# A change to a kernel

A Trainium2 kernel in raw Bass. Each change is traced through the code before it is run; then its result is given, and at the end why.

## The inputs

From the reference program:

~~~python
kernel_name = 'mk_recurrent_d2_jaxref_r4_c12e85'
~~~

The reference program's inputs, by name, type and shape:

~~~text
L0_attn_x: float32 [8, 512, 256]
L0_attn_Wq: float32 [256, 256]
L0_attn_Wk: float32 [256, 256]
L0_attn_Wv: float32 [256, 256]
L0_attn_norm_w: float32 [8, 32]
L0_attn_Wo: float32 [256, 256]
L0_attn_bo: float32 [256]
L0_attn_diff_weight: float32 []
L0_ffn_w_route: float32 [8, 256]
L0_ffn_compress: float32 [16, 256]
L0_ffn_routed: float32 [8, 256, 16]
L1_attn_W_in: float32 [3072, 256]
L1_attn_b_in: float32 [3072]
L1_attn_k_dist_emb: float32 [11, 64]
L1_attn_v_dist_emb: float32 [11, 64]
L1_attn_W_out: float32 [256, 1024]
L1_attn_b_out: float32 [256]
L1_ffn_theta: float32 [256, 256]
L1_ffn_phi: float32 [256, 256]
L1_ffn_theta_noise: float32 [256, 256]
L1_ffn_phi_noise: float32 [256, 256]
~~~

## The kernel

This version passes the check below. Parts that the changes do not touch are left out, as marked.

~~~python
from contextlib import ExitStack
import numpy as np
import concourse.bass as bass
from concourse import mybir
F32 = mybir.dt.float32
F32R = mybir.dt.float32r
I32 = mybir.dt.int32
ALU = mybir.AluOpType
ACT = mybir.ActivationFunctionType
X = mybir.AxisListType.X
P = 128
B, S, E = 8, 512, 256
KC = E // P
QT = S // P
# ... lines 15 to 18 left out
HG = 4
HALF = 4
UNITS = 16
NE, R = 8, 16
WCAT = E + NE + R
# ... lines 24 to 26 left out
PAIRS = 2
SUMS = PAIRS * HALF
# ... lines 29 to 35 left out
H1 = 16
D1 = 64
HP = H1 // 2
NREL = 8
NS = 64
NT1 = S // NS
TOK = NS * B
TT = TOK // P
BLK = 32
# ... lines 45 to 48 left out
def wait(eng, sem, value):
    if not (isinstance(value, int) and value <= 0):
        eng.wait_ge(sem, value)
def stand_alone(eng, passed):
    eng.sem_inc(passed, 1)
def over_batches(eng, body, before=1, after=1):
# ... lines 55 to 77 left out
def layer0_jobs(b):
    nxt = not (isinstance(b, int) and b >= B - 1)
    prv = not (isinstance(b, int) and b < 1)
    jobs = []
    for slot, (kind, shift, k) in zip(SLOTS, JOBS):
        by_half = kind in ("PROJ", "M")
# ... lines 84 to 97 stand in the diff
ROOM = 16384
class Shared:
    def __init__(self, nc, ctx):
        def sb(name, shape, dt=F32):
            return ctx.enter_context(nc.sbuf_tensor(name, shape, dt))
        def rooms(*shapes):
            parts, at = [], 0
            for shape in shapes:
                size = int(np.prod(shape))
                part = room[:, at:at + size]
                names = "abc"[:len(shape)]
                if len(shape) > 1:
                    part = part.rearrange(f"p ({' '.join(names)}) -> p {' '.join(names)}",
                                          **{n: d for n, d in zip(names[:-1], shape[:-1])})
                parts.append(part)
                at += size
            assert at == ROOM
            return parts
# ... lines 116 to 132 stand in the diff
        self.bqkv = sb("bqkv", [P, 3 * HP])
        self.apart = sb("apart", [P, BLK])
        self.own = sb("own", [P, NREL])
# ... lines 136 to 153 stand in the diff
        self.g_psum = ctx.enter_context(nc.semaphore("g_psum1"))
        self.g_ok = ctx.enter_context(nc.semaphore("g_ok1"))
        self.sin_ok = ctx.enter_context(nc.semaphore("sin_ok1"))
        self.cs_high = ctx.enter_context(nc.semaphore("cs_high1"))
        self.x_load = ctx.enter_context(nc.semaphore("x_load1"))
        self.x1_stored_even = ctx.enter_context(nc.semaphore("x1_stored_even"))
        self.x1_stored_odd = ctx.enter_context(nc.semaphore("x1_stored_odd"))
# ... lines 161 to 187 stand in the diff
    def less_turns(self, dve, step):
        a, op = step // 8, step % 8
        ang, turns = self.ang[a], self.turns[a]
        if step == 0:
            dve.wait_ge(self.theta_load, 16 * self.THETA_LOADS)
# ... lines 193 to 196 left out
        if op == 1:
            dve.tensor_scalar(turns, ang, float(1 / (2 * np.pi)), ROUND, ALU.mult, ALU.add).then_inc(self.trig, 1)
        if op == 2:
            dve.tensor_scalar(turns, turns, ROUND, None, ALU.subtract).then_inc(self.trig, 1)
        if 3 <= op < 6:
            dve.scalar_tensor_tensor(ang, turns, -TWO_PI[op - 3], ang, op0=ALU.mult, op1=ALU.add).then_inc(self.trig, 1)
        if op == 6:
# ... lines 204 to 214 stand in the diff
            return ctx.enter_context(nc.sbuf_tensor(name, shape, dt))
        def bank(name):
            return ctx.enter_context(nc.psum_tensor(name, [P, 512], F32))
# ... lines 218 to 224 stand in the diff
        routed = sb("routed", [P, E])
        bo = sb("bo", [P, E])
# ... lines 227 to 230 left out
        mhalf = sb("mhalf", [P, QT])
        xb, xn = shared.xb, shared.xn
# ... lines 233 to 241 stand in the diff
        negmax = sb("negmax", [P, 2, HG, QT])
        mh, ml = sb("mh", [HG * QT, P], F32R), sb("ml", [HG * QT, P], F32R)
# ... lines 244 to 246 left out
        at = shared.at
# ... lines 248 to 251 left out
        ot = sb("ot", [P, KC, S])
# ... lines 253 to 255 left out
        th, sg = sb("th", [P, QT, E]), sb("sg", [P, 2, QT, E])
# ... lines 257 to 259 left out
        xr, x1o = sb("xr", [P, QT, E]), sb("x1o", [P, 2, E])
# ... lines 261 to 263 left out
        d_bank = bank("d_bank")
# ... lines 265 to 270 left out
        m.w_load = sem("w_load0")
# ... lines 272 to 280 left out
        m.xt_psum = sem("xt_psum0")
        m.xt_high = sem("xt_high0")
        m.xt_low = sem("xt_low0")
        m.xt_sum = sem("xt_sum0")
# ... lines 285 to 287 left out
        m.parked = sem("parked0")
        m.stacked = sem("stacked0")
        m.v_psum = sem("v_psum0")
# ... lines 291 to 300 left out
        m.a_done = sem("a_done0")
        m.d_done = sem("d_done0")
        m.a_evac = sem("a_evac0")
        m.d_evac = sem("d_evac0")
        m.td_psum = sem("td_psum0")
# ... lines 306 to 313 left out
        m.ot_evac = sem("ot_evac0")
        m.prod_ok = sem("prod_ok0")
        m.ones = sem("ones0")
# ... lines 317 to 324 left out
        m.zt_evac = sem("zt_evac0")
# ... lines 326 to 338 left out
        def x1_tile(b, t):
            return shared.q2[:, t, :] if isinstance(b, int) and b >= B - 1 else x1o[:, t % 2, :]
# ... lines 341 to 347 stand in the diff
        PARKS, FILLS = 16 * 6, 16 * 4
        block = ctx.enter_context(nc.Block())
        @block.sync
        def _(sp):
            sp.dma_start(xb[:, :, :], io["x"][0].rearrange("(t p) c -> p t c", p=P)).then_inc(m.x_load, 16)
# ... lines 353 to 396 left out
            sp.wait_ge(m.ones, HALF)
            load_x(1)
            for i in range(3):
                park_parts(i)
                if i == 2:
# ... lines 402 to 416 stand in the diff
                            if not (isinstance(b, int) and b >= B - 2):
# ... lines 418 to 423 stand in the diff
                        store_x1(i, 0)
                if isinstance(b, int) and b >= B - 1:
                    store_x1(b - 1, 1)
                if not (isinstance(b, int) and b < 1):
                    store_x1(b - 1, 2)
                    store_x1(b - 1, 3)
# ... lines 430 to 437 left out
                return out
            over_batches(sp, body, 2, 2)
# ... lines 440 to 446 stand in the diff
                store_x1(B - 1, t)
            sp.wait_ge(shared.x1_stored_even, 16 * (QT // 2) * (B - 1))
# ... lines 449 to 453 left out
        def _(pe):
            pe.wait_ge(m.w_load, 16 * LOADS)
            def job(kind, i, k, bank):
# ... lines 457 to 480 left out
                if kind == "TD":
                    pe.wait_ge(m.d_evac, i + 1)
                    for t in range(QT):
                        mm = pe.transpose(bank[:, t * P:(t + 1) * P], dt_[:, t * P:(t + 1) * P], ident[:, :])
                    mm.then_inc(m.td_psum, 1)
                if kind == "TA":
                    pe.wait_ge(m.a_evac, HALF * (i + 1))
                    for hf in range(HALF):
                        mm = pe.transpose(bank[:, hf * P:(hf + 1) * P], at[:, hf, k * P:(k + 1) * P], ident[:, :])
                    mm.then_inc(m.ta_psum, 1)
                if kind == "OT":
                    pe.wait_ge(m.o_ok, B - 1 + QT if isinstance(i, int) and i >= B - 1 else i + 1)
# ... lines 493 to 498 stand in the diff
                        mm = pe.transpose(bank[:, t * P:(t + 1) * P], z[:, t, :, :].rearrange("p e r -> p (e r)"),
                                          ident[:, :])
                    mm.then_inc(m.zt_psum, 1)
# ... lines 502 to 618 left out
            wait(pe, *drained(*prev))
            pe.wait_ge(m.max_done, B * HALF * UNITS)
            pe.wait_ge(m.exp_done, B * HALF * UNITS)
# ... lines 622 to 638 stand in the diff
                job(kind, i, k, last_banks[n % len(last_banks)])
        @block.scalar
        def _(act):
            act.wait_ge(m.w_load, 16 * LOADS)
            act.activation(wqk_h[:, :, :, :], wqk, ACT.Copy).then_inc(m.wsplit, 1)
# ... lines 644 to 651 left out
            def side(kind, i, k, bank=misc):
# ... lines 653 to 672 left out
                if kind == "DEV":
                    act.wait_ge(m.d_done, SUMS * (i + 1))
                    wait(act, m.td_psum, i)
                    act.activation(dt_[:, :], d_bank[:, :], ACT.Copy).then_inc(m.d_evac, 1)
                if kind == "SQ":
# ... lines 678 to 681 left out
                    act.activation(th[:, k, :], o[:, k, :], ACT.Square, accum_out=ss[:, k:k + 1]).then_inc(m.ss_ok, 1)
                if kind == "OT":
# ... lines 684 to 689 stand in the diff
                if kind == "WF":
# ... lines 691 to 693 left out
                    act.activation(th[:, k, :], bank[:, E:2 * E], ACT.Tanh).then_inc(m.tanh_ok, 1)
# ... lines 695 to 697 left out
            def normalise(b, tiles):
                act.wait_ge(m.nmr_ok, b + 1)
                wait(act, m.xt_psum, KC * b)
                for t in tiles:
                    act.activation(xn[:, t, :], xb[:, t, :], ACT.Identity, scale=rstd[:, t:t + 1],
                                   bias=nmr[:, t:t + 1]).then_inc(m.xn_ok, 1)
            def values_out(y, hf):
                act.wait_ge(m.a_done, 4 * (y + 1))
                if hf % 2:
# ... lines 707 to 715 stand in the diff
            act.wait_ge(m.fold, 5)
            def body(b):
                first = isinstance(b, int) and b < 1
                jobs = layer0_jobs(b)
                for hf in range(HALF):
                    for w in range(UNITS):
                        exp_tile(b, hf, w)
                        if w == EVAC_STEP:
                            if hf == 1:
                                wait(act, m.ta_psum, QT * b)
                            if hf or not first:
                                values_out(HALF * b + hf - 1, (hf - 1) % HALF)
                        if (hf, w) in NORMS and not (isinstance(b, int) and b >= B - 1):
                            normalise(b + 1, (NORMS.index((hf, w)),))
                        if (hf, w) == DEVAC and not first:
# ... lines 731 to 757 stand in the diff
            dve.memset(shared.halfpi[:, :], float(np.pi / 2)).then_inc(shared.consts, 1)
            def norm_stats(b, tiles):
                dve.wait_ge(m.x_load, 16 * (b + 1))
                for t in tiles:
                    dve.bn_stats(stat[:, t, :], xb[:, t, :]).then_inc(m.stats, 1)
# ... lines 763 to 877 left out
            def body(b):
                first = isinstance(b, int) and b < 1
                last = isinstance(b, int) and b >= B - 1
                jobs = layer0_jobs(b)
                for hf in range(HALF):
                    for w in range(UNITS):
                        ahead = hf * UNITS + w + LEAD
                        if not (last and ahead >= HALF * UNITS):
                            max_tile(HALF * UNITS * b + ahead, ahead % UNITS, ahead // UNITS % 2)
                        if not (isinstance(b, int) and b >= B - 2):
                            for n in range(2):
                                if (hf, w) == STATS[n]:
                                    norm_stats(b + 2, (2 * n, 2 * n + 1))
                            if (hf, w) == NORM_ENDS:
# ... lines 892 to 910 stand in the diff
        def _(pool):
            def rstd_of(b):
# ... lines 913 to 915 left out
                pool.tensor_scalar(negm[:, :], mv[:, :, 0], -1.0, None, ALU.mult).then_inc(m.negm_ok, 1)
# ... lines 917 to 1015 left out
    for hp in range(HP):
# ... lines 1017 to 1026 left out
def layer1(nc, io, shared, x1_dram, out):
    with ExitStack() as ctx:
        def sb(name, shape, dt=F32):
            return ctx.enter_context(nc.sbuf_tensor(name, shape, dt))
        def banks(name, n=1):
            return ctx.enter_context(nc.psum_tensor(name, [P, n, 512], F32))
        def sem(name):
            return ctx.enter_context(nc.semaphore(name))
        win_h, win_l = shared.win_h, shared.win_l
        cs_h, cs_l = shared.cs_h, sb("cs_l", [P, KC, 2 * E], F32R)
# ... lines 1037 to 1059 stand in the diff
        pd = sb("pd", [P, TT, H1, NREL])
# ... lines 1061 to 1067 stand in the diff
        o_ps = banks("o_ps", 2)
# ... lines 1069 to 1081 stand in the diff
        m.aggr = sem("aggr1")
        m.veps_ok = sem("veps_ok1")
        m.rstd_ok = sem("rstd_ok1")
# ... lines 1085 to 1090 stand in the diff
        m.r_flip = sem("r_flip1")
        m.r_sum = sem("r_sum1")
        m.rm_ok = sem("rm_ok1")
        m.v_psum = sem("v_psum1")
# ... lines 1095 to 1133 left out
        def drained(kind, i, k):
            return {"V": (m.v_ok, 2 * TT * i + k + 1), "Q": (m.qk_ok, 2 * HP * i + 2 * k + 1),
                    "K": (m.qk_ok, 2 * HP * i + 2 * k + 2), "F": (m.sq_ok, TT * i + k + 1),
                    "W": (m.so_ok, TT * i + W_DONE.get(k, 0)), "R": (m.r_evac, i + 1), "XT": (m.xt_low, KC * i + k + 1),
                    "PD": (m.pdt_ok, i + 1)}[kind]
# ... lines 1139 to 1145 stand in the diff
            def rows(i):
                return x1_dram.rearrange("n s c -> (n s) c").rearrange("(i t p) c -> i p t c", t=TT, p=P)[i]
            def load_x(i):
                wait(sp, m.xn_ok, i)
                stand_alone(sp, m.sp_passed)
                sp.dma_start(xb[:, :, :], rows(i)).then_inc(m.x_load, 16)
            sp.dma_start(bout[:, :], io["bout"].partition_broadcast(P)).then_inc(m.bout_load, 16)
            def body(i):
                wait(sp, m.x2_ok, TT * i)
                stand_alone(sp, m.sp_passed)
                sp.dma_start(xr[:, :, :], rows(i)).then_inc(m.xr_load, 16)
                if not (isinstance(i, int) and i >= NT1 - 1):
                    load_x(i + 1)
                if isinstance(i, int) and i == 0:
                    sp.wait_ge(shared.x1_stored_even, 16 * (B * QT // 2 - 1))
                    sp.wait_ge(shared.x1_stored_odd, 16 * (B * QT // 2))
                o_rows = out.rearrange("n s c -> (n s) c").rearrange("(i t p) c -> i t p c", t=TT, p=P)
                for t in range(TT):
                    sp.wait_ge(m.x2_ok, TT * i + t + 1)
                    stand_alone(sp, m.sp_passed)
                    sp.dma_start(o_rows[i, W_ORDER[t]], so[:, t % 2, :]).then_inc(m.stored[t % 2], 16)
            over_batches(sp, body)
            for stored in m.stored:
                sp.wait_ge(stored, 16 * NT1 * TT // 2)
        @block.tensor
        def _(pe):
# ... lines 1172 to 1178 stand in the diff
                    for a, b in ((w_h, x_h), (w_h, x_l), (w_l, x_h)):
                        mm = pe.matmul(dst, a(kc), b(kc), start=(n == 0), stop=(n == 3 * KC - 1))
                        n += 1
                mm.then_inc(inc, 1)
            def transposes(i, kc, bank=misc):
# ... lines 1184 to 1186 left out
                for t in range(TT):
                    mm = pe.transpose(bank[:, t * P:(t + 1) * P], xn[:, t, kc * P:(kc + 1) * P], ident[:, :])
                mm.then_inc(m.xt_psum, 1)
                if bank is misc:
                    prev_misc[0] = ("XT", i, kc)
            def free_pr(i, kind, k):
                n = through_pr.index((kind, k))
                if n >= 2:
                    wait(pe, *drained(through_pr[n - 2][0], i, through_pr[n - 2][1]))
# ... lines 1196 to 1227 stand in the diff
                    if isinstance(i, int) and i == 0 and (kind, k) == ("F", 0):
# ... lines 1229 to 1242 stand in the diff
                              lambda kc: xt_h[:, kc, k * P:(k + 1) * P], lambda kc: xt_l[:, kc, k * P:(k + 1) * P],
                              lambda kc: cs_h[:, kc, :], lambda kc: cs_l[:, kc, :], m.f_psum)
                    if kind == "S":
# ... lines 1246 to 1300 left out
        def _(act):
# ... lines 1302 to 1306 left out
            for a in range(2):
                act.activation(cs_h[:, :, E * a:E * (a + 1)], cs[a], ACT.Copy).then_inc(m.cs_high, 1)
            def transposed(i, kc, bank=misc):
                act.wait_ge(m.xt_psum, KC * i + kc + 1)
                if kc == 0:
                    wait(act, m.qk_psum, 2 * HP * i)
# ... lines 1313 to 1324 stand in the diff
                act.activation(ex[:, k % 2, :, :, :], sc[:, k % 2, :, :, :], ACT.Exp, scale=D1 ** -0.5).then_inc(m.ex_ok, 1)
            def body(i):
                last = isinstance(i, int) and i >= NT1 - 1
                for kind, k in steps:
                    if isinstance(i, int) and i == 0 and (kind, k) == ("Q", 0):
                        act.wait_ge(m.g_psum, 3)
                        act.activation(ud[:, :], fin[:, 0:E], ACT.Copy).then_inc(m.g_ok, 1)
# ... lines 1332 to 1375 left out
        def _(dve):
# ... lines 1377 to 1464 left out
            def distances(i):
                dve.wait_ge(m.p15_sum, 2 * NREL * (i + 1))
                wait(dve, m.pd_psum, i)
                by_head = pd[:, :, :, :].rearrange("p t h r -> p h t r")
                dve.tensor_copy(by_head[:, :, :, 0:1], p15[:, :, :, NREL - 1:NREL]).then_inc(m.pd_ok, 1)
                dve.tensor_tensor(by_head[:, :, :, 1:], p15[:, :, :, NREL:], p15[:, :, :, NREL - 2::-1], ALU.add).then_inc(m.pd_ok, 1)
            def read_output(i, n):
# ... lines 1472 to 1479 left out
                dve.tensor_tensor(so[:, n % 2, :], bank[:, 0:E], bout[:, :], ALU.add).then_inc(m.so_ok, 1)
            def gate_output(i, n):
                t = W_ORDER[n]
                dve.wait_ge(m.so_ok, TT * i + n + 1)
                dve.scalar_tensor_tensor(so[:, n % 2, :], so[:, n % 2, :], 0.5, q2[:, t, :], op0=ALU.mult,
                                         op1=ALU.mult).then_inc(m.sg_ok, 1)
                dve.wait_ge(m.sg_ok, TT * i + n + 1)
                if n == 0:
# ... lines 1488 to 1497 stand in the diff
            dve.wait_ge(m.cs_high, 2)
            for a in range(2):
# ... lines 1500 to 1506 stand in the diff
                key_distances(i)
                for half in range(2):
                    for s in range(NREL):
                        own_keys(i, half, s)
# ... lines 1511 to 1541 left out
        def _(pool):
# ... lines 1543 to 1554 left out
            def less_maximum(i, k):
                pool.wait_ge(m.mx_ok, HP * i + k + 1)
                pool.tensor_tensor(sc[:, k % 2, :, :, :], sc[:, k % 2, :, :, :],
                                   mx[:, k % 2, :, :].unsqueeze(3).to_broadcast([P, 2, TT, BLK]),
                                   ALU.subtract).then_inc(m.sub_ok, 1)
            def weigh(i, k):
                pool.wait_ge(m.rc_ok, HP * i + k + 1)
                pool.tensor_tensor(ex[:, k % 2, :, :, :], ex[:, k % 2, :, :, :],
# ... lines 1563 to 1570 stand in the diff
                for g in range(4):
                    if g % 2 == 0:
                        pool.wait_ge(m.r_sum, NREL * (2 * i + g // 2 + 1))
                    heads = slice(4 * g, 4 * (g + 1))
                    pool.tensor_tensor(
                        rm[:, heads, :, :].rearrange("p h t (n s) -> p (h t) n s", n=4),
                        rt[:, heads, :, :].rearrange("p h t s -> p (h t) s").unsqueeze(2).to_broadcast([P, 4 * TT, 4, NREL]),
                        apart[:, :].rearrange("p (n s) -> p n s", n=4).unsqueeze(1).to_broadcast([P, 4 * TT, 4, NREL]),
                        ALU.add).then_inc(m.rm_ok, 1)
                wait(pool, m.pd_ok, 2 * i)
                stand_alone(pool, m.pool_passed)
                pool.memset(p15[:, :, :, :], 0.0).then_inc(m.p15_zero, 1)
                for k in range(HP):
                    if k >= 1:
                        weigh(i, k - 1)
                    less_maximum(i, k)
                    if k == 2 and not last:
                        rstd_of(i + 1)
                weigh(i, HP - 1)
                for t in range(TT):
                    pool.wait_ge(m.sq_ok, TT * i + t + 1)
                    if t == 0:
                        wait(pool, m.x2_ok, TT * i)
                    pool.tensor_tensor(q2[:, t, :], sq[:, t % 2, 0:E], sq[:, t % 2, E:2 * E], ALU.add).then_inc(m.q2_ok, 1)
# ... lines 1595 to 1597 left out
    kdx = np.zeros((2, D1, 2, NREL), np.float32)
    vdx = np.zeros((2, D1, HP, H1, NREL), np.float32)
    for h in range(2):
        kdx[h, :, h, :] = kd.T
        for hp in range(HP):
# ... lines 1603 to 1643 left out
        shared = Shared(nc, ctx)
# ... lines 1645 to 1651 left out
    arrays, io = {}, []
# ... lines 1653 to 1661 left out
~~~

## The check

Each version is built for the chip and then run in the instruction-level simulator with its race detector on. The run must end, and the outputs must be finite and agree with the reference within bounds. A version can fail by a data race, a semaphore race, a deadlock, NaN or inf, wrong values, a read of memory that it has not written, or a refusal by the build. The simulator fills memory that was never written with NaN and refuses most reads of bytes that still belong to an earlier tile.

## Change 1, to the kernel above

~~~diff
--- before.py
+++ after.py
@@ -84,14 +84,18 @@
         if (shift < 0 and not prv) or (shift >= (4 if by_half else 1) and not nxt):
             continue
         jobs.append((slot, kind, HALF * b + shift if by_half else b + shift, k))
-    return jobs
+    return jobs if nxt else sorted(jobs + list(LAST_SLOTS))
 FIRST_JOBS = [("XT", 0, 0), ("XT", 0, 1), ("PROJ", 0, 0), ("PROJ", 1, 0), ("V", 0, 0), ("V", 0, 1),
               ("PROJ", 2, 0), ("M", 0, 0)]
 LAST_JOBS = [("ZT", B - 1, 0), ("TA", B - 1, 0), ("TA", B - 1, 1), ("TD", B - 1, 0), ("TA", B - 1, 2), ("TA", B - 1, 3),
              ("OT", B - 1, 0), ("OT", B - 1, 1)] + [("WF", B - 1, t) for t in range(QT)]
-TRIG = tuple((1, w) for w in (0, 1, 2, 3, 4, 8, 9, 10)) + tuple((2, w) for w in (0, 1, 2, 3, 8, 9, 10))
-WIN_PIECES = 8
-WIN_BATCHES = (1, B - 2)
+TRIG = ((2, 9), (2, 10), (2, 11), (2, 12), (3, 0), (3, 1), (3, 2), (3, 3), (3, 4), (3, 7), (3, 9), (3, 11), (3, 12),
+        (3, 13), (3, 14))
+PARTS = (2, 0, 1)
+HIGH = ((1, 10), (1, 12), (2, 4), (2, 8), (3, 2), (3, 6))
+LOW = ((2, 6), (2, 7), (2, 13), (2, 14), (3, 8), (3, 10))
+KDB = (2, 8)
+LAST_SLOTS = (((2, 9), "GK", B - 1, 0), ((2, 13), "BETA", B - 1, 0))
 TWO_PI = (6.28125, 0.0019350051879882812, 3.019916050561733e-07)
 ROUND = 1.5 * 2.0 ** 23
 PI_BELOW = 3.1415925
@@ -116,17 +120,22 @@
         room_at = -(-nc.sbuf_base // 32) * 32
         room = sb("room", [P, ROOM])
         sb("stacks", [P, 2 * HALF * HG // 2 * S])
-        assert nc.sbuf_base == room_at + 4 * (ROOM + 2 * HALF * HG // 2 * S)
+        sb("spent", [P, KC * 3 * H1 * D1])
+        stacks_at = room_at + 4 * ROOM
+        spent_at = stacks_at + 4 * 2 * HALF * HG // 2 * S
+        assert nc.sbuf_base == spent_at + 4 * KC * 3 * H1 * D1
         def at(name, shape, dt, offset):
             return nc.alloc_sbuf_tensor_at(name, shape, dt, offset=offset)[(slice(None),) * len(shape)]
         self.probs, self.sums, self.at, self.xb, self.xn = rooms(
             (4, HG, S), (2, HG, S), (HALF, S), (QT, E), (QT, E))
-        self.low, self.ot, self.q2, self.th, self.wout, self.sq, self.kt = rooms(
+        low, self.ot, self.q2, self.th, self.wout, self.sq, self.kt = rooms(
             (KC * 3 * H1 * D1,), (HP, TOK), (TT, E), (TT, E), (HP, E), (2, 2 * E), (2, TOK))
-        self.wqn = self.ot[:, 0:4, :].rearrange("p a b -> p (a b)").rearrange("p (h c) -> p h c", h=HP)
+        self.pt = [low[:, i * KC * 2 * E:(i + 1) * KC * 2 * E].rearrange("p (h t k) -> p h t k", h=2, t=TT) for i in range(2)]
+        self.xn1, self.xr1, self.xt1 = [low[:, i * KC * 2 * E:(i + 1) * KC * 2 * E] for i in range(2, 5)]
         self.vdx = self.ot[:, 4:6, :].rearrange("p a b -> p (a b)").rearrange("p (h c) -> p h c", h=HP)
-        self.kdb = self.ot[:, 6, 0:HP * 2 * NREL].rearrange("p (h c) -> p h c", h=HP)
-        self.ones = self.ot[:, 7, 0:P]
+        self.wqn, self.ones = sb("wqn", [P, HP, E]), sb("ones", [P, P])
+        self.kdb = sb("kdb", [P, HP, 2 * NREL])
+        self.beta = sb("beta", [P, H1, NREL])
         halves = [part[:, i, :].rearrange("p (k n) -> p k n", k=KC) for part in (self.sq, self.kt) for i in range(2)]
         self.ang, self.turns = halves[0::2], halves[1::2]
         self.ident = sb("ident", [P, P])
@@ -136,18 +145,26 @@
         self.kdx = sb("kdx", [P, 2, NREL])
         self.win = sb("win", [P, KC, 3 * H1 * D1])
         self.work = self.win[:, :, :].rearrange("p k n -> p (k n)")
-        wide = KC * 3 * H1 * D1
-        stacks_at = room_at + 4 * ROOM
         slot = 4 * HG // 2 * S
         self.qst = [at(f"qst{i}", [P, HG // 2, S], F32R, stacks_at + 2 * i * slot) for i in range(HALF)]
         self.kst = [at(f"kst{i}", [P, HG // 2, S], F32R, stacks_at + (2 * i + 1) * slot) for i in range(HALF)]
-        assert 4 * wide == 2 * (HALF - 1) * slot
-        self.win_l = at("win_l", [P, KC, 3 * H1 * D1], F32R, room_at)
-        self.win_h = at("win_h", [P, KC, 3 * H1 * D1], F32R, stacks_at)
-        self.cs_h = at("cs_h", [P, KC, 2 * E], F32R, stacks_at + 4 * wide)
-        self.xb1 = at("xb1", [P, TT, E], F32, stacks_at + 4 * (wide + 2 * KC * E))
+        part = 4 * KC * H1 * D1
+        assert part == 2 * slot
+        self.win_h, self.win_l = [None] * 3, [None] * 3
+        for n, p in enumerate(PARTS):
+            self.win_h[p] = at(f"win_h{p}", [P, KC, H1 * D1], F32R, stacks_at + n * part)
+            self.win_l[p] = at(f"win_l{p}", [P, KC, H1 * D1], F32R, spent_at + n * part)
+        self.cs_h = at("cs_h", [P, KC, 2 * E], F32R, stacks_at + 3 * part)
+        self.xb1 = at("xb1", [P, TT, E], F32, stacks_at + 3 * part + 4 * 2 * KC * E)
+        self.xt = at("xt", [P, KC, S], F32, spent_at)
+        self.xt_h, self.xt_l = [at(name, [P, KC, S], F32R, spent_at + (i + 1) * 4 * KC * S)
+                                for i, name in enumerate(("xt_h", "xt_l"))]
+        self.wqk_h, self.wqk_l = [at(name, [P, KC, HALF, P], F32R, spent_at + (i + 3) * 4 * KC * S)
+                                  for i, name in enumerate(("wqk_h", "wqk_l"))]
+        self.qk_h, self.qk_l = [at(name, [P, S], F32R, spent_at + (i + 10) * 4 * S) for i, name in enumerate(("qk_h", "qk_l"))]
         self.gk = sb("gk", [P, KC, H1, NREL])
         self.halfpi = sb("halfpi", [P, 1])
+        self.kdb_ok = ctx.enter_context(nc.semaphore("kdb_ok1"))
         self.consts = ctx.enter_context(nc.semaphore("consts1"))
         self.w_high = ctx.enter_context(nc.semaphore("w_high1"))
         self.w_low = ctx.enter_context(nc.semaphore("w_low1"))
@@ -161,27 +178,26 @@
         self.x1_stored_first = ctx.enter_context(nc.semaphore("x1_stored_first"))
         self.k_load = ctx.enter_context(nc.semaphore("k_load1"))
         self.w_load = ctx.enter_context(nc.semaphore("w_load1"))
-        self.b_load = ctx.enter_context(nc.semaphore("b_load1"))
+        self.u_load = ctx.enter_context(nc.semaphore("u_load1"))
         self.theta_load = ctx.enter_context(nc.semaphore("theta_load1"))
         self.trig = ctx.enter_context(nc.semaphore("trig1"))
-    B_LOADS, K_LOADS, THETA_LOADS = 3, 4, 4
-    def load_weights(self, sp, io, n):
-        cols = slice(n * 3 * H1 * D1 // WIN_PIECES, (n + 1) * 3 * H1 * D1 // WIN_PIECES)
-        sp.dma_start(self.win[:, :, cols],
-                     io["win"].rearrange("(k p) n -> p k n", p=P)[:, :, cols]).then_inc(self.w_load, 16)
-    def load_angles(self, sp, io):
+    K_LOADS, U_LOADS, THETA_LOADS = 6, 2, 4
+    def load_weights(self, sp, io):
+        for part in PARTS:
+            for k in range(KC):
+                cols = slice(part * H1 * D1, (part + 1) * H1 * D1)
+                sp.dma_start(self.win[:, k, cols], io["win"][k * P:(k + 1) * P, cols]).then_inc(self.w_load, 16)
+    def load_small(self, sp, io):
+        for dst, src in ((self.kdx[:, :, :], io["kdx"]), (self.bqkv[:, :], io["bqkv"]), (self.ones[:, :], io["ones"]),
+                         (self.apart[:, :], io["apart"]), (self.own[:, :], io["own"]),
+                         (self.wqn[:, :, :], io["wqn"].rearrange("(h p) c -> p h c", p=P))):
+            sp.dma_start(dst, src).then_inc(self.k_load, 16)
         for dst, name in ((self.ang[0], "theta"), (self.turns[0], "theta_noise"), (self.ang[1], "phi"),
                           (self.turns[1], "phi_noise")):
             sp.dma_start(dst, io[name].rearrange("(k p) n -> p k n", p=P)).then_inc(self.theta_load, 16)
-        for dst, src in ((self.kdx[:, :, :], io["kdx"]), (self.bqkv[:, :], io["bqkv"]),
-                         (self.apart[:, :], io["apart"]), (self.own[:, :], io["own"])):
-            sp.dma_start(dst, src).then_inc(self.k_load, 16)
-    def load_first(self, sp, io):
-        sp.dma_start(self.wqn, io["wqn"].rearrange("(h p) c -> p h c", p=P)).then_inc(self.b_load, 16)
     def load_last(self, sp, io):
-        for dst, src in ((self.ones, io["ones"]), (self.vdx, io["vdx"]),
-                         (self.wout, io["wout"].rearrange("(h p) c -> p h c", p=P))):
-            sp.dma_start(dst, src).then_inc(self.k_load, 16)
+        for dst, src in ((self.vdx, io["vdx"]), (self.wout, io["wout"].rearrange("(h p) c -> p h c", p=P))):
+            sp.dma_start(dst, src).then_inc(self.u_load, 16)
     def load_tokens(self, sp, x1_dram):
         sp.dma_start(self.xb1, x1_dram.rearrange("n s c -> (n s) c").rearrange("(i t p) c -> i p t c", t=TT, p=P)[0]
                      ).then_inc(self.x_load, 16)
@@ -204,11 +220,22 @@
             dve.tensor_scalar(ang, ang, PI_BELOW, -PI_BELOW, ALU.min, ALU.max).then_inc(self.trig, 1)
         if op == 7:
             dve.scalar_tensor_tensor(turns, ang, -1.0, ang, op0=ALU.mult, op1=ALU.max).then_inc(self.trig, 1)
-    def low_weights(self, dve, n, part):
+    def high_weights(self, act, n):
+        if n == 0:
+            act.wait_ge(self.w_load, 16 * 3 * KC)
+        part, k = PARTS[n // KC], n % KC
+        act.activation(self.win_h[part][:, k, :], self.win[:, k, part * H1 * D1:(part + 1) * H1 * D1],
+                       ACT.Copy).then_inc(self.w_high, 1)
+    def low_weights(self, dve, n):
         dve.wait_ge(self.w_high, n + 1)
-        cols = slice(part * H1 * D1, (part + 1) * H1 * D1)
-        dve.tensor_tensor(self.win_l[:, :, cols], self.win[:, :, cols],
-                          self.win_h[:, :, cols].bitcast(F32), ALU.subtract).then_inc(self.w_low, 1)
+        part, k = PARTS[n // KC], n % KC
+        dve.tensor_tensor(self.win_l[part][:, k, :], self.win[:, k, part * H1 * D1:(part + 1) * H1 * D1],
+                          self.win_h[part][:, k, :].bitcast(F32), ALU.subtract).then_inc(self.w_low, 1)
+    def scaled_distances(self, dve):
+        dve.wait_ge(self.k_load, 16 * self.K_LOADS)
+        for hp in range(HP):
+            dve.tensor_scalar(self.kdb[:, hp, :], self.kdx[:, :, :].rearrange("p a b -> p (a b)"), self.bqkv[:, hp:hp + 1],
+                              None, ALU.mult).then_inc(self.kdb_ok, 1)
 def layer0(nc, io, io1, shared, x1_dram):
     with ExitStack() as ctx:
         def sb(name, shape, dt=F32):
@@ -218,7 +245,7 @@
         def sem(name):
             return ctx.enter_context(nc.semaphore(name))
         ident = shared.ident
-        wqk_h, wqk_l = sb("wqk_h", [P, KC, HALF, P], F32R), sb("wqk_l", [P, KC, HALF, P], F32R)
+        wqk_h, wqk_l = shared.wqk_h, shared.wqk_l
         wcat = sb("wcat", [P, KC, WCAT])
         wo = sb("wo", [P, KC, E])
         normw = sb("normw", [P, KC])
@@ -233,9 +260,7 @@
         stat, mv = sb("stat", [P, QT, 6]), sb("mv", [P, QT, 2])
         veps, rstd = sb("veps", [P, QT]), sb("rstd", [P, QT])
         negm, nmr = sb("negm", [P, QT]), sb("nmr", [P, QT])
-        xt = sb("xt", [P, KC, S])
-        xt_h, xt_l = sb("xt_h", [P, KC, S], F32R), sb("xt_l", [P, KC, S], F32R)
-        qk_h, qk_l = sb("qk_h", [P, S], F32R), sb("qk_l", [P, S], F32R)
+        xt, xt_h, xt_l, qk_h, qk_l = shared.xt, shared.xt_h, shared.xt_l, shared.qk_h, shared.qk_l
         qst, kst = shared.qst, shared.kst
         v = sb("v", [P, QT, E])
         lc = sb("lc", [P, QT, NE + R])
@@ -341,7 +366,7 @@
         def drained(kind, i, k):
             return {"XT": (m.xt_low, KC * i + k + 1), "PROJ": (m.qk_low, i + 1), "V": (m.lc_ok, QT * i + k + 1),
                     "M": (m.m_low, i + 1), "TD": (m.recip_ok, i + 1), "TA": (m.an_ok, QT * i + k + 1),
-                    "GK": (shared.g_ok, 1), "OT": (m.ot_evac, KC * i + k + 1), "ZT": (m.zt_evac, i + 1),
+                    "GK": (shared.g_ok, 1), "BETA": (shared.g_ok, 2), "OT": (m.ot_evac, KC * i + k + 1), "ZT": (m.zt_evac, i + 1),
                     "WF": (m.wf_gate, QT * i + k + 1)}[kind]
         LOADS = 10
         GATES = 17
@@ -402,15 +427,10 @@
                     place_max(0, 0)
                 fill_stacks(i, i)
             def body(b):
-                if isinstance(b, int) and b >= B - 1:
-                    sp.wait_ge(m.xt_psum, KC * B)
-                    shared.load_angles(sp, io1)
                 for hf, v_, kind, i, k in slots(b):
                     if kind == "PROJ":
                         park_parts(i)
                         fill_stacks(i, k)
-                        if isinstance(b, int) and b in WIN_BATCHES:
-                            shared.load_weights(sp, io1, HALF * WIN_BATCHES.index(b) + hf)
                     if kind == "M":
                         place_max(i, k)
                         if hf == 0:
@@ -418,6 +438,11 @@
                                 load_x(b + 2)
                             if not (isinstance(b, int) and b < 1):
                                 load_residual(b - 1)
+                            if isinstance(b, int) and b >= B - 1:
+                                shared.load_weights(sp, io1)
+                        if hf == 1 and isinstance(b, int) and b >= B - 1:
+                            sp.wait_ge(m.xt_psum, KC * B)
+                            shared.load_small(sp, io1)
                         if hf == 3 and not (isinstance(b, int) and b < 1):
                             store_x1(b - 1, 1)
                     if (kind, k) == ("WF", 1):
@@ -440,7 +465,6 @@
             load_residual(B - 1)
             sp.wait_ge(m.a_done, 16 * B)
             sp.wait_ge(m.d_done, SUMS * B)
-            shared.load_first(sp, io1)
             sp.wait_ge(m.ta_psum, QT * B)
             shared.load_last(sp, io1)
             for t in range(2):
@@ -493,6 +517,20 @@
                     for t in range(QT):
                         mm = pe.transpose(bank[:, t * P:(t + 1) * P], o[:, t, k * P:(k + 1) * P], ident[:, :])
                     mm.then_inc(m.ot_psum, 1)
+                if kind == "GK":
+                    pe.wait_ge(shared.k_load, 16 * shared.K_LOADS)
+                    for hp in range(HP):
+                        for kc in range(KC):
+                            mm = pe.matmul(bank[:, kc * P + 2 * NREL * hp:kc * P + 2 * NREL * (hp + 1)],
+                                           shared.wqn[:, hp, kc * P:(kc + 1) * P],
+                                           shared.kdx[:, :, :].rearrange("p a b -> p (a b)"), start=True, stop=True)
+                    mm.then_inc(shared.g_psum, 1)
+                if kind == "BETA":
+                    pe.wait_ge(shared.kdb_ok, HP)
+                    for hp in range(HP):
+                        mm = pe.matmul(bank[:, 2 * NREL * hp:2 * NREL * (hp + 1)], shared.ones[:, :], shared.kdb[:, hp, :],
+                                       start=True, stop=True)
+                    mm.then_inc(shared.g_psum, 1)
                 if kind == "ZT":
                     pe.wait_ge(m.z_ok, i + 1)
                     for t in range(QT):
@@ -622,17 +660,6 @@
             for n, (kind, i, k) in enumerate(LAST_JOBS):
                 if n >= len(last_banks):
                     pe.wait_ge(*drained(*LAST_JOBS[n - len(last_banks)]))
-                if (kind, k) == ("OT", 0):
-                    pe.wait_ge(m.td_psum, B)
-                    pe.wait_ge(m.d_evac, B)
-                    pe.wait_ge(shared.b_load, 16)
-                    pe.wait_ge(shared.k_load, 16 * shared.K_LOADS)
-                    for hp in range(HP):
-                        for kc in range(KC):
-                            mm = pe.matmul(d_bank[:, kc * P + 2 * NREL * hp:kc * P + 2 * NREL * (hp + 1)],
-                                           shared.wqn[:, hp, kc * P:(kc + 1) * P],
-                                           shared.kdx[:, :, :].rearrange("p a b -> p (a b)"), start=True, stop=True)
-                    mm.then_inc(shared.g_psum, 1)
                 if kind == "WF" and k == 0:
                     pe.wait_ge(m.ot_evac, KC * B)
                     pe.wait_ge(m.zt_evac, B)
@@ -684,6 +711,14 @@
                     act.wait_ge(m.ot_psum, KC * i + k + 1)
                     wait(act, m.wf_psum, QT * i)
                     act.activation(ot[:, k, :], bank[:, :], ACT.Copy).then_inc(m.ot_evac, 1)
+                if kind == "GK":
+                    act.wait_ge(shared.g_psum, 1)
+                    act.activation(shared.gk[:, :, :, :].rearrange("p k h r -> p (k h r)"), bank[:, 0:KC * P],
+                                   ACT.Copy).then_inc(shared.g_ok, 1)
+                if kind == "BETA":
+                    act.wait_ge(shared.g_psum, 2)
+                    act.activation(shared.beta[:, :, :].rearrange("p h r -> p (h r)"), bank[:, 0:P],
+                                   ACT.Copy).then_inc(shared.g_ok, 1)
                 if kind == "ZT":
                     act.wait_ge(m.zt_psum, i + 1)
                     act.activation(zt[:, :], bank[:, :], ACT.Copy).then_inc(m.zt_evac, 1)
@@ -707,9 +742,6 @@
                     act.activation(at[:, hf, :], a_bank[:, :], ACT.Copy, scale=neg_dw[:, 0:1]).then_inc(m.a_evac, 1)
                 else:
                     act.activation(at[:, hf, :], a_bank[:, :], ACT.Copy).then_inc(m.a_evac, 1)
-            def high_weights(part):
-                cols = slice(part * H1 * D1, (part + 1) * H1 * D1)
-                act.activation(shared.win_h[:, :, cols], shared.win[:, :, cols], ACT.Copy).then_inc(shared.w_high, 1)
             normalise(0, range(QT))
             for n, (kind, i, k) in enumerate(FIRST_JOBS):
                 side(kind, i, k, first_banks[n % len(first_banks)])
@@ -731,27 +763,21 @@
                             side("DEV", b - 1, 0)
                         if (hf, w) == GATE_EXP:
                             side("GEXP", b, 0)
+                        if isinstance(b, int) and b >= B - 1 and (hf, w) in HIGH:
+                            shared.high_weights(act, HIGH.index((hf, w)))
                         for (jh, jw), kind, i, k in jobs:
                             if (jh, jw) == (hf, w):
                                 side(kind, i, k)
                         if not first and (hf, w) in SQUARES:
                             side("SQ", b - 1, SQUARES.index((hf, w)))
             over_batches(act, body, 2, 2)
-            act.wait_ge(shared.w_load, 16 * WIN_PIECES)
-            high_weights(2)
             side("DEV", B - 1, 0)
             values_out(HALF * B - 1, HALF - 1)
-            high_weights(0)
             for n, (kind, i, k) in enumerate(LAST_JOBS):
                 side(kind, i, k, last_banks[n % len(last_banks)])
-                if (kind, k) == ("ZT", 0):
-                    high_weights(1)
                 if (kind, k) == ("TA", QT - 1):
                     for t in range(QT):
                         side("SQ", i, t)
-                    act.wait_ge(shared.g_psum, 1)
-                    act.activation(shared.gk[:, :, :, :].rearrange("p k h r -> p (k h r)"), d_bank[:, 0:KC * P],
-                                   ACT.Copy).then_inc(shared.g_ok, 1)
         @block.vector
         def _(dve):
             dve.memset(mhalf[:, :], -0.5).then_inc(m.mhalf_ok, 1)
@@ -892,19 +918,22 @@
                                 norm_ends(b + 2)
                         if last and (hf, w) in TRIG:
                             shared.less_turns(dve, TRIG.index((hf, w)))
+                        if last and (hf, w) in LOW:
+                            if LOW.index((hf, w)) == 0:
+                                dve.wait_ge(m.v_psum, QT * B)
+                                dve.wait_ge(m.xt_sum, B)
+                                dve.wait_ge(m.parked, PARKS * HALF * B)
+                            shared.low_weights(dve, LOW.index((hf, w)))
+                        if last and (hf, w) == KDB:
+                            shared.scaled_distances(dve)
                         if (hf, w) in GATE:
                             gate(b, GATE.index((hf, w)))
                         for (jh, jw), kind, i, k in jobs:
                             if (jh, jw) == (hf, w):
                                 side(kind, i, k)
             over_batches(dve, body, 2, 2)
-            dve.wait_ge(m.a_done, 16 * B)
-            dve.wait_ge(m.d_done, SUMS * B)
-            shared.low_weights(dve, 0, 2)
             for kind, i, k in [("TD", B - 1, 0)] + [("TA", B - 1, t) for t in range(QT)]:
                 side(kind, i, k, last_banks[LAST_JOBS.index((kind, i, k)) % len(last_banks)])
-            for n, part in ((1, 0), (2, 1)):
-                shared.low_weights(dve, n, part)
             for k in range(QT):
                 side("WF", B - 1, k, last_banks[LAST_JOBS.index(("WF", B - 1, k)) % len(last_banks)])
         @block.gpsimd
@@ -1037,23 +1066,24 @@
         wout = shared.wout
         gk = shared.gk
         ud = sb("ud", [P, E])
-        beta = sb("beta", [P, H1, NREL])
+        beta = shared.beta
         bqkv, bout = shared.bqkv, sb("bout", [P, E])
         ident, apart, own, kdx = shared.ident, shared.apart, shared.own, shared.kdx
         mhalf = sb("mhalf1", [P, TT])
         work = shared.work
         v = work[:, 0:TT * H1 * D1].rearrange("p (t n) -> p t n", t=TT)
         rm = work[:, TT * H1 * D1:].rearrange("p (h t k) -> p h t k", t=TT, h=H1)
-        xb, xn, xr = shared.xb1, sb("xn1", [P, TT, E]), sb("xr1", [P, TT, E])
+        xb = shared.xb1
+        xn, xr = [part.rearrange("p (t n) -> p t n", t=TT) for part in (shared.xn1, shared.xr1)]
         stat, mv = sb("stat1", [P, TT, 6]), sb("mv1", [P, TT, 2])
         veps, rstd = sb("veps1", [P, TT]), sb("rstd1", [P, TT])
-        xt = sb("xt1", [P, KC, TOK])
+        xt = shared.xt1.rearrange("p (k n) -> p k n", k=KC)
         xt_h, xt_l = sb("xt_h1", [P, KC, TOK], F32R), sb("xt_l1", [P, KC, TOK], F32R)
         qt, kt = sb("qt", [P, 2, TOK]), shared.kt
         sc, ex = sb("sc", [P, 2, 2, TT, BLK]), sb("ex", [P, 2, 2, TT, BLK])
         mx, sm, rc = sb("mx", [P, 2, 2, TT]), sb("sm", [P, 2, 2, TT]), sb("rc", [P, 2, 2, TT])
         ec = sb("ec", [P, 2, 2, TT, NREL])
-        pt = [sb(f"pt{i}", [P, 2, TT, P]) for i in range(2)]
+        pt = shared.pt
         ot = shared.ot
         r15, rt = sb("r15", [P, H1, TT, 2 * NREL - 1]), sb("rt", [P, H1, TT, NREL])
         p15, pc = sb("p15", [P, H1, TT, 2 * NREL - 1]), sb("pc", [P, H1, TT, NREL])
@@ -1061,7 +1091,7 @@
         pdt = sb("pdt", [P, TOK])
         sq, q2, th = shared.sq, shared.q2, shared.th
         so = sb("so", [P, 2, E])
-        wqn, vdx, kdb, ones = shared.wqn, shared.vdx, shared.kdb, shared.ones
+        vdx = shared.vdx
         cs = (shared.turns[0], shared.ang[1])
         pr = banks("pr", 2)
         s_ps = banks("s_ps", 2)
@@ -1069,13 +1099,12 @@
         misc = banks("misc1")[:, 0, :]
         fin = banks("fin")[:, 0, :]
         m = Semaphores()
-        m.w_high, m.w_low, m.k_load = shared.w_high, shared.w_low, shared.k_load
+        m.w_low, m.u_load = shared.w_low, shared.u_load
         m.bout_load = sem("bout_load1")
         m.sin_ok, m.cs_high = shared.sin_ok, shared.cs_high
         m.cs_low = sem("cs_low1")
         m.zero_pt = sem("zero_pt1")
         m.consts_ok = sem("consts_ok1")
-        m.kdb_ok = sem("kdb_ok1")
         m.g_psum, m.g_ok = shared.g_psum, shared.g_ok
         m.x_load = shared.x_load
         m.stats = sem("stats1")
@@ -1085,6 +1114,7 @@
         m.xn_ok = sem("xn_ok1")
         m.xt_psum = sem("xt_psum1")
         m.xt_high = sem("xt_high1")
+        m.xt_ok = sem("xt_ok1")
         m.xt_low = sem("xt_low1")
         m.r_psum = sem("r_psum1")
         m.r_evac = sem("r_evac1")
@@ -1139,7 +1169,6 @@
         steps = layer1_steps()
         through_pr = [x for x in steps if x[0] in "VQKF"] + [("W", 1), ("W", 2)]
         assert len(through_pr) % 2 == 0
-        KLOADS = shared.K_LOADS + shared.B_LOADS
         block = ctx.enter_context(nc.Block())
         @block.sync
         def _(sp):
@@ -1172,7 +1201,10 @@
             prev_misc = [None]
             def misc_free():
                 if prev_misc[0] is not None:
-                    wait(pe, *drained(*prev_misc[0]))
+                    kind, i, k = prev_misc[0]
+                    wait(pe, *drained(kind, i, k))
+                    if kind == "XT":
+                        pe.wait_ge(m.xt_ok, KC * i + k + 1)
             def three(dst, w_h, w_l, x_h, x_l, inc):
                 n = 0
                 for kc in range(KC):
@@ -1196,32 +1228,33 @@
                 elif not (isinstance(i, int) and i < 1):
                     wait(pe, *drained(through_pr[n - 2][0], i - 1, through_pr[n - 2][1]))
                 return pr[:, n % 2, :]
-            pe.wait_ge(m.k_load, 16 * KLOADS)
-            pe.wait_ge(m.kdb_ok, HP)
-            for hp in range(HP):
-                mm = pe.matmul(o_ps[:, 1, 2 * NREL * hp:2 * NREL * (hp + 1)], ones, kdb[:, hp, :],
-                               start=True, stop=True)
-            mm.then_inc(m.g_psum, 1)
             for kc in range(KC):
                 transposes(0, kc, (misc, fin)[kc])
-            pe.wait_ge(m.w_low, 1)
+            pe.wait_ge(m.w_low, 3 * KC)
             pe.wait_ge(m.zero_pt, 2)
-            def body(i):
-                last = isinstance(i, int) and i >= NT1 - 1
-                if not isinstance(i, int):
-                    prev_misc[0] = ("PD", i - 1, 0)
+            def distances(i):
                 misc_free()
-                pe.wait_ge(m.xt_low, KC * (i + 1))
+                pe.wait_ge(m.xt_ok, KC * (i + 1))
                 for t in range(TT):
                     for kc in range(KC):
                         mm = pe.matmul(misc[:, t * P:(t + 1) * P], xt[:, kc, t * P:(t + 1) * P],
                                        gk[:, kc, :, :].rearrange("p h r -> p (h r)"), start=(kc == 0), stop=(kc == KC - 1))
                 mm.then_inc(m.r_psum, 1)
                 prev_misc[0] = ("R", i, 0)
+            def body(i):
+                last = isinstance(i, int) and i >= NT1 - 1
+                first = isinstance(i, int) and i == 0
+                if not isinstance(i, int):
+                    prev_misc[0] = ("PD", i - 1, 0)
+                if not first:
+                    distances(i)
+                pe.wait_ge(m.xt_low, KC * (i + 1))
                 for kind, k in steps:
+                    if first and (kind, k) == ("V", 2):
+                        distances(i)
                     if isinstance(i, int) and i == 0 and (kind, k) == ("Q", 0):
-                        pe.wait_ge(m.w_low, 3)
-                        pe.wait_ge(m.xt_low, KC)
+                        pe.wait_ge(m.u_load, 16 * shared.U_LOADS)
+                        pe.wait_ge(m.xt_ok, KC)
                         for hp in range(HP):
                             mm = pe.matmul(fin[:, 0:E], vdx[:, hp, :], wout[:, hp, :], start=(hp == 0), stop=(hp == HP - 1))
                         mm.then_inc(m.g_psum, 1)
@@ -1229,14 +1262,14 @@
                         pe.wait_ge(m.cs_low, 2)
                     if kind == "V":
                         t, half = k // 2, k % 2
-                        c = 2 * H1 * D1 + 512 * half
+                        c = 512 * half
                         three(free_pr(i, kind, k),
                               lambda kc: xt_h[:, kc, t * P:(t + 1) * P], lambda kc: xt_l[:, kc, t * P:(t + 1) * P],
-                              lambda kc: win_h[:, kc, c:c + 512], lambda kc: win_l[:, kc, c:c + 512], m.v_psum)
+                              lambda kc: win_h[2][:, kc, c:c + 512], lambda kc: win_l[2][:, kc, c:c + 512], m.v_psum)
                     if kind in ("Q", "K"):
-                        c = H1 * D1 * (kind == "K") + P * k
+                        part, c = int(kind == "K"), P * k
                         three(free_pr(i, kind, k),
-                              lambda kc: win_h[:, kc, c:c + P], lambda kc: win_l[:, kc, c:c + P],
+                              lambda kc: win_h[part][:, kc, c:c + P], lambda kc: win_l[part][:, kc, c:c + P],
                               lambda kc: xt_h[:, kc, :], lambda kc: xt_l[:, kc, :], m.qk_psum)
                     if kind == "F":
                         three(free_pr(i, kind, k),
@@ -1313,12 +1346,10 @@
                     wait(act, m.f_psum, TT * i)
                     wait(act, m.v_psum, 2 * TT * i)
                     wait(act, m.r_psum, i)
-                act.activation(xt[:, kc, :], bank[:, :], ACT.Copy)
                 act.activation(xt_h[:, kc, :], bank[:, :], ACT.Copy).then_inc(m.xt_high, 1)
+                act.activation(xt[:, kc, :], bank[:, :], ACT.Copy).then_inc(m.xt_ok, 1)
             for kc in range(KC):
                 transposed(0, kc, (misc, fin)[kc])
-            act.wait_ge(m.g_psum, 2)
-            act.activation(beta[:, :, :].rearrange("p h r -> p (h r)"), o_ps[:, 1, 0:P], ACT.Copy).then_inc(m.g_ok, 1)
             def exp_pair(i, k):
                 act.wait_ge(m.sub_ok, HP * i + k + 1)
                 wait(act, m.pt_ok, 4 * (HP * i + k - 1))
@@ -1488,10 +1519,6 @@
                     dve.wait_ge(m.xr_load, 16 * (i + 1))
                 dve.tensor_tensor(so[:, n % 2, :], so[:, n % 2, :], xr[:, t, :], ALU.add).then_inc(m.x2_ok, 1)
             norm_stats(0)
-            dve.wait_ge(m.k_load, 16 * KLOADS)
-            for hp in range(HP):
-                dve.tensor_scalar(kdb[:, hp, :], kdx[:, :, :].rearrange("p a b -> p (a b)"), bqkv[:, hp:hp + 1], None,
-                                  ALU.mult).then_inc(m.kdb_ok, 1)
             normalise(0)
             for kc in range(KC):
                 low_parts(0, kc, (misc, fin)[kc])
@@ -1500,7 +1527,6 @@
                 cols = slice(E * a, E * (a + 1))
                 dve.tensor_tensor(cs_l[:, :, cols], cs[a], cs_h[:, :, cols].bitcast(F32),
                                   ALU.subtract).then_inc(m.cs_low, 1)
-            dve.wait_ge(m.g_ok, 2)
             dve.wait_ge(m.bout_load, 16)
             def body(i):
                 last = isinstance(i, int) and i >= NT1 - 1
@@ -1563,8 +1589,6 @@
                                    rc[:, k % 2, :, :].unsqueeze(3).to_broadcast([P, 2, TT, BLK]),
                                    ALU.mult).then_inc(m.p_ok, 1)
             rstd_of(0)
-            pool.wait_ge(m.k_load, 16 * KLOADS)
-            pool.wait_ge(m.w_low, 3)
             def body(i):
                 last = isinstance(i, int) and i >= NT1 - 1
                 wait(pool, m.sc_ok, HP * i)
~~~

### Trace

1. Hunks in order.
   - `layer0_jobs` adds `LAST_SLOTS` (GK, BETA) to the last batch. New tables: `TRIG`, `PARTS`, `HIGH`, `LOW`, `KDB`.
   - `Shared` gets `spent` (24 KiB), own `wqn`, `ones`, `kdb`, `beta`. `win_h` and `win_l` become three parts, over `stacks` and `spent`. Layer 0's `xt`, `xt_h`, `xt_l`, `wqk_*`, `qk_*` move into `spent`. Layer 1's `pt`, `xn1`, `xr1`, `xt1` move into `low`.
   - Loads become 6 on `w_load`, 6 on `k_load`, 2 on `u_load`, 4 on `theta_load`. `high_weights`, `low_weights`, `scaled_distances` run inside batch B-1.
   - PE and ACT gain GK and BETA jobs on `misc`; the tail versions go. DVE's tail waits on `a_done` and `d_done` go.
   - Layer 1 loses its beta matmul, the `kdb` ops and the pool waits. `distances(i)` moves for trip 0. ACT's `xt` copy moves after `xt_h`, with new `xt_ok`.

2. Geometry of `spent`. KC*S*4 = 4096 bytes each for `xt`, `xt_h`, `xt_l`, `wqk_h`, `wqk_l` gives 20480. The `qk` offset is 10*4*512 = 20480, and two tiles of 2048 end at 24576 = 4*2*3*1024. Exact.

   For the stacks, slot = 4*4//2*512 = 4096 and part = 8192 = two slots, so the assert holds. `win_h[2]` covers qst0/kst0, `win_h[0]` qst1/kst1, `win_h[1]` qst2/kst2. `cs_h` and `xb1` cover stack 3.

   `low` has 6144 floats, and five pieces of 1024 reach 5120. The `rooms` sum is 6144+4096+1024+1024+2048+1024+1024 = 16384.

3. SBUF space. Printed shared tiles come to about 159 KB. Layer 0 gave up exactly the 24576 bytes that `spent` takes, so it grows by 9728. Layer 1 grows by 34304 - 20992 = 13312, and its printed tiles add about 41 KB, roughly 200 KB against some 213 KB. Several allocations are left out, so the total cannot be formed.

4. Does ACT overwrite a stack still being read? `HIGH` runs after `exp_tile(b, hf, w)`. At (1,10) ACT has consumed a half-1 unit, and the Trainium skill's tensor page says MATMULs complete in program order, so the half-0 matmuls are finished before qst0 (n=0) is written. n=1 at (1,12) writes kst0. n=2,3 at (2,4),(2,8) write stack 1 after a half-2 exp. n=4,5 at (3,2),(3,6) write stack 2 after a half-3 exp. Every write follows its half.

5. Does DVE overwrite `spent` too early? First LOW, at (2,6), waits `v_psum` QT*B = 32, `xt_sum` B, and `parked` 96*32 = 3072. V's reads of `xt` are covered by the first. PROJ's reads of `xt_h`, `xt_l`, `wqk_*` and the DMA reads of `qk_*` precede parking of half 31, covered by the third. The per-batch count of `xt_sum` is in left-out lines; the name and one per batch fit a sum of high and low.

6. Do the DVE waits on ACT close a cycle? LOW n waits `w_high >= n+1`:
   - (2,6) on (1,10)
   - (2,7) on (1,12)
   - (2,13) on (2,4)
   - (2,14) on (2,8)
   - (3,8) on (3,2)
   - (3,10) on (3,6)

   Each producer sits earlier in the schedule. `w_load` reaches 96 = 16*3*2, from three parts times KC DMAs issued at M with hf 0. No printed wait makes an earlier ACT slot need a later DVE slot.

7. GK and BETA. Tuple form `((2, 9), "GK", B - 1, 0)` matches `(slot, kind, i, k)`, and `sorted` compares slots, then strings. SP issues `load_small` at M with hf 1, after `xt_psum` KC*B = 16, which is complete from batch 6's work plus the prologue. The angle destinations `sq` and `kt` lie on `xb` and `xn`, whose last readers precede those transposes or are those transposes.

   `k_load` counts six: kdx, bqkv, ones, apart, own, wqn, and `K_LOADS` is 6. DVE at (2,8) waits 96, then raises `kdb_ok` to 8; PE's BETA waits 8. GK writes columns kc*128 + 16*hp up to 256 with single start/stop matmuls, so nothing accumulates. `drained` gives g_ok 1 and 2, and ACT's increments come in that order. In layer 1 the third `g_psum` is `fin`, matching `act.wait_ge(m.g_psum, 3)`.

8. Removed waits. Pool's `w_low` wait guarded `rm` over `work`, which is `win`. Pool still waits `r_sum` before writing `rm`, and DVE produces that after its LOW ops. `v` over `work` follows `v_psum`, which PE issues after `w_low` 6. `apart` and `own` arrive under `k_load`, which DVE waited on at (2,8), and pool reaches `apart` through `r_sum`. DVE's dropped `a_done` wait guarded `low`; its TA sides follow PE work behind the last value matmuls, and ACT's `values_out` waits `a_done`. SP waits `a_done` 16*B before any later load.

9. Layer 1, trip 0. PE issues V0 and V1 into the two `pr` banks, then `distances(0)` at ("V", 2), before `free_pr` waits for V0's drain. DVE evacuates R, and R needs `xt_low` and `xt_ok`, both raised before the loop bodies of ACT and DVE, so no cycle appears. `misc_free` for ("XT",0,0) waits `xt_low` 1 and `xt_ok` 1. `fin` is rewritten only after `xt_ok` 2. Later trips issue R at the top, after PD's drain, as earlier.

10. The reordered copy. ACT now does `xt_h` (inc `xt_high`), then reads the same bank again for `xt` (inc `xt_ok`). `low_parts(0, kc, (misc, fin)[kc])` receives that bank and is an unchanged function, so it cannot wait on the new `xt_ok`. Can DVE read the bank while ACT's second copy reads it? Yes: nothing orders them. Bytes are only read, so no value changes. The Trainium skill's PSUM page says ACT-read with DVE-read of one bank and quadrant also collides on silicon. The check's detector is stated for accesses that nothing orders, with bank conflicts included; whether it counts two reads is not stated. The body of `low_parts` is left out, so which operand it takes is inferred from its argument.

    If it read `xt` from SBUF instead, that would be a plain race; but `drained` frees the bank by `xt_low`, which fits a bank read. PE's next write is held by both counts.

11. u_load. `load_last` issues vdx and wout, 32 = 16*2, after `a_done`, `d_done` and `ta_psum`. PE waits 32 before the `fin` matmuls. `vdx` sits in the old `sums` and `wout` in the old `at`, both finished by then.

12. Weighing. Capacities, counts, overlays and slot order close on the printed lines. The riskiest new ordering access is `win_l` over layer 0's `xt` and `qk`, closed by the three waits at `LOW` index 0. The one open place is ACT and DVE both reading the transposed bank; it alters no value, but would be met as a bank conflict if two reads count. Forecast: the version more likely passes, with that conflict the leading way to fail.

Verdict before the run: it passes the check (chance of passing: 57 in 100).

### Result

The version failed with a data race.

~~~text
PsumBankConflict: PSUM bank conflict (core 0): DVE READ(misc1) and the earlier Activation READ(misc1) both use PSUM bank 6, partitions 0-31, and nothing orders them: the earlier instruction is Activation instruction #839 and engine DVE is only synchronized with Activation instructions through #838.
Prior Instruction I-9425 : ACT Activation out=[dt.float32@room_set+4096:[[16384, 128], [1, 512]]] in=[dt.float32@misc1_set:[[512, 128], [1, 512]], 0, 1, 0] func=ActivationFunctionType.Copy  update:S[xt_ok1]++1
Current Instruction I-9939 : DVE TensorTensor wait:S[xt_high1]>=1 out=[dt.float32r@xt_l1_set:[[1024, 128], [1, 512]]] in=[dt.float32@misc1_set:[[512, 128], [1, 512]], dt.float32@xt_h1_set:[[1024, 128], [1, 512]]] op=AluOpType.subtract  update:S[xt_low1]++1
~~~

## Trying a fix

Step 10 found it: Activation #839 is the `xt` copy (`xt_ok1`), while DVE's wait on `xt_high1` covers only #838, the `xt_h` copy. Bank 6, `misc1`, thus has two unordered readers. Putting `xt` first orders both ACT reads without an ACT wait on DVE, which could close a cycle.

~~~diff
--- before.py
+++ after.py
@@ -1347,6 +1347,6 @@
                     wait(act, m.v_psum, 2 * TT * i)
                     wait(act, m.r_psum, i)
+                act.activation(xt[:, kc, :], bank[:, :], ACT.Copy).then_inc(m.xt_ok, 1)
                 act.activation(xt_h[:, kc, :], bank[:, :], ACT.Copy).then_inc(m.xt_high, 1)
-                act.activation(xt[:, kc, :], bank[:, :], ACT.Copy).then_inc(m.xt_ok, 1)
             for kc in range(KC):
                 transposed(0, kc, (misc, fin)[kc])
~~~

DVE's `xt_high` wait now follows both ACT reads, for `misc` and `fin` and in every trip. No semaphore count or buffer changes, `xt_ok` still releases PE, and the copies had this order before the change, so no new cycle appears. The remaining risk is a later fault in layer 1 that the first one hid, such as the moved `distances(0)` or left-out waits. Passing is likely. Chance of passing: 83 in 100.

The patched version passed the check.

The run confirms that putting the `xt` copy ahead of `xt_h` ends the conflict and that the check meets no later fault behind it; the patched version was not run on a chip. The patch cures the fault. It gives up one line of the change, `xt_h` first. That DVE waits `xt_high` "in every trip", and that an ACT wait on DVE "could close a cycle", rest on left-out lines.

## Why change 1 failed

The deciding rule is that ScalarE and VectorE may not use one PSUM bank and quadrant unordered, reads included. It comes from the Trainium skill's PSUM page, and the check applied it too. Before the change the `xt` copy stood first and the increment sat on the later ACT instruction; the same page gives ACT as a strict FIFO, so that one increment covered both reads. On silicon the failing version is at risk if the two reads overlap: the page reports `PSUM_COLLISION` and wrong data for a ScalarE read with a VectorE read. This kernel was not run on a chip.

The trace in hindsight. Step 10 found the place and the pair, then let it go: "whether it counts two reads is not stated", and step 12 forecast a pass. It leaned on "Bytes are only read, so no value changes", which step 12 repeated as "it alters no value". The PSUM page it cited says the opposite: colliding readers mostly get wrong data, reads against reads included. Step 10 also said that the detector is stated "with bank conflicts included"; the check as printed names data races and does not mention bank conflicts, and it is the result that reports this conflict as a data race.

Step 12 also claimed too much with "Capacities, counts, overlays and slot order close on the printed lines". Step 3 had said that the SBUF total "cannot be formed" from them, and step 5 that the per-batch count of `xt_sum` is left out. Neither decided the result.

To carry over. When two accesses of one PSUM bank on an engine are reordered around an increment, check that another engine released by that increment cannot read or write the same bank and quadrant while the later access runs. Two engines' accesses of one bank and quadrant conflict when nothing orders them, even where both only read.
